# Layer norm, sliding-window attention with sink keys, and quantized feed-forward layer

A Trainium2 kernel in raw Bass, and a series of changes to it. Each change is traced through the code, then its result is given.

The kernel walks 16 batches with 4 key-value groups each, 64 units in all, and every engine runs its own instruction stream, ordered only by semaphores. For a unit, PE fills `BANK_Q` with the queries of four heads, and ACT and DVE split them into high and low fp16 halves in `Qs`, step 0 in the first 128 columns and eight steps of 28 queries per head after it. `scores` multiplies each step with 64 keys (4 sinks and a window of 60) into `BANK_S`, and DVE, Pool and ACT mask, shift, exponentiate and normalise the rows. `p_transpose` and `pv` turn the probabilities and multiply them with the values, and the output projection and the quantized feed-forward layer follow. PSUM banks are shared between stages, so semaphore counts also keep two engines out of one bank.

## The inputs

The reference program's inputs, by name, type and shape:

~~~text
L0_attn_x: float32 [16, 256, 256]
L0_attn_wq: float32 [2048, 256]
L0_attn_wk: float32 [512, 256]
L0_attn_wv: float32 [512, 256]
L0_attn_wo: float32 [256, 2048]
L0_ffn_weight: float32 [256, 256]
L0_ffn_bias: float32 [256]
~~~

## The kernel

This version passes the check below. Parts that the changes do not touch are left out, as marked.

~~~python
from contextlib import ExitStack
import concourse.bass as bass
from concourse import mybir
F32 = mybir.dt.float32
F16 = mybir.dt.float16
BF16 = mybir.dt.bfloat16
I32 = mybir.dt.int32
ALU = mybir.AluOpType
ACT = mybir.ActivationFunctionType
AX = mybir.AxisListType
B, T, D = 16, 256, 256
H, KV, HD = 16, 4, 128
NT = 9
STEP, WIN, KEYS = 28, 32, 64
P_UP = 32768.0
MAGIC = 12582912.0
NU = B * KV
FIRST = 7
CHUNKS = [(0, 8), (8, 9)]
PAIRS = [(0, 0), (0, 1), (1, 0)]
BANK_Q = (0, 1)
BANK_S = (2, 3)
BANK_PT = 2
BANK_F = 3
BANK_O = (4, 5)
BANK_KV = 6
BANK_OUT = 7
KV_TILE = ((0, 0), (1, 0), (1, 1), (0, 1))
def q0_of(s):
    return 0 if s == 0 else STEP * s + 4
def step_rows(s):
    return 4 * (q0_of(s + 1) - q0_of(s))
def output_pieces(j):
    out = []
    for s in range(NT):
        c0, c1 = max(q0_of(s), 128 * j), min(q0_of(s + 1), 128 * j + 128)
        if c0 < c1:
            out.append((s, c0, c1))
    return out
def build(nc, x_d, wq_d, wk_d, wv_d, wo_d, wf_d, bias_d, mask_d, idh_d, idb_d, idf_d, out_d):
    with ExitStack() as ctx:
        def sb(name, shape, dt):
            return ctx.enter_context(nc.sbuf_tensor(name, shape, dt))
        def sem(name):
            return ctx.enter_context(nc.semaphore(name))
        X = sb("X", [128, 2 * B, D], F32)
# ... lines 47 to 71 left out
        osc = sb("osc", [128, 1], F32)
        ft = sb("ft", [128, 8], F32)
        cst = sb("cst", [128, 4], F32)
        st = sb("st", [128, 2, 2, 6], F32)
        mv = sb("mv", [128, 2, 2, 2], F32)
        rs = sb("rs", [128, 2, 2, 2], F32)
        xn = sb("xn", [128, 2, D], F32)
        xhl = sb("xhl", [128, 2, 2, D], F16)
        xT = sb("xT", [128, 2, 2, 2, T], F16)
        Qs = sb("Qs", [128, 2, 2, 4 * T], F16)
        Kw = sb("Kw", [128, 2, KV, 2, 8, KEYS], F16)
        Vn = sb("Vn", [128, 2, 2, 512], F16)
        VW0 = sb("VW0", [128, 8, 2, 512], F16)
        VW = [VW0[:, :, :, :],
              big[:, :, :].rearrange("p g n -> p (g n)").bitcast(F16).rearrange("p (w l n) -> p w l n", w=8, l=2)]
        Sm = sb("Sm", [128, 2, NT, KEYS], F32)
        mx = sb("mx", [128, 2, NT], F32)
        sm = sb("sm", [128, 2, NT], F32)
        sg = sb("sg", [128, 2, NT], F32)
        rr = sb("rr", [128, 2, NT], F32)
        E = sb("E", [128, 2, NT, KEYS], F32)
        Pn = small[:, :, 0:NT * KEYS].rearrange("p u (s k) -> p u s k", k=KEYS)
        PP = sb("PP", [128, 2, NT, 2, KEYS], F16)
        PT = sb("PT", [128, 2, 1024], F16)
        OT = pool16[:, 0:4096].rearrange("p (u l h t) -> p u l h t", u=2, l=2, h=4)
# ... lines 97 to 106 left out
        kept = nc.dram_tensor("values", (2, T, 2, 512), F16).ap()
        ps = ctx.enter_context(nc.psum_tensor("ps", [128, 8, 512], F32))
        banks = [ps[:, i, :] for i in range(8)]
        def half(i, dt):
            return banks[i].bitcast(dt)
# ... lines 112 to 123 left out
        ft_ps, fm_ps = sem("ft_ps"), sem("fm_ps")
        out_last_ps = [[sem(f"out_last_ps{g}{t}") for t in range(2)] for g in range(KV)]
        ln_h = sem("ln_h")
        k_h, v_h, q_h, expd = sem("k_h"), sem("v_h"), sem("q_h"), sem("expd")
        p_h, o_h = sem("p_h"), sem("o_h")
        f_t = sem("f_t")
        cst_ok, ln_st, ln_xn, xt_ok = sem("cst_ok"), sem("ln_st"), sem("ln_xn"), sem("xt_ok")
        osc_ok, esc_ok = sem("osc_ok"), sem("esc_ok")
        k_l, v_l, q_l = sem("k_l"), sem("v_l"), sem("q_l")
        qs_h, qs_l = sem("qs_h"), sem("qs_l")
        s_m, s_mx, p_r = sem("s_m"), sem("s_mx"), sem("p_r")
        pt_ok, o_l = sem("pt_ok"), sem("o_l")
        f_x2, f_st, f_xn, f_s, f_xr, f_xq = (sem("f_x2"), sem("f_st"), sem("f_xn"), sem("f_s"),
                                             sem("f_xr"), sem("f_xq"))
        f_y, f_z, wf_s = sem("f_y"), sem("f_z"), sem("wf_s")
        z_ok, ld_z = sem("z_ok"), sem("ld_z")
        ln_rs, ln_l, s_d, p_n, p_l = (sem("ln_rs"), sem("ln_l"), sem("s_d"),
                                            sem("p_n"), sem("p_l"))
        f_d, f_n, f_pk = sem("f_d"), sem("f_n"), sem("f_pk")
        f_rs, f_o, f_xb = sem("f_rs"), sem("f_o"), sem("f_xb")
        TILES = ["k", "v"] + [f"q{g}" for g in range(KV)] + [f"o{g}" for g in range(KV)]
        SCALES = {"q0": 0, "q1": 1, "q2": 2, "q3": 3, "k": 4, "v": 5, "o": 6}
        SUMS_ORDER = ("k", "q0", "v", "q1", "q2", "q3", "o")
        SCALE_OPS = 3
# ... lines 148 to 152 left out
        def w_tile(name):
            if name[0] == "o":
                return wo32[:, int(name[1]), :].rearrange("p (h d) -> p h d", h=4)
            if name[0] == "q":
                return big[:, int(name[1]), :].rearrange("p (k r) -> p k r", k=2)
            return small[:, "kv".index(name), :].rearrange("p (k r) -> p k r", k=2)
        def w_loaded(name):
            return {"k": ld_k, "v": ld_v}.get(name) or (ld_o if name[0] == "o" else ld_q)[int(name[1])]
# ... lines 161 to 169 left out
        def all_sums(name):
            return banks[BANK_OUT if name == "o" else BANK_O[1]][:, SCALES[name]:SCALES[name] + 1]
        x_v = x_d.rearrange("b (t p) d -> b p t d", p=128)
        out_v = out_d.rearrange("b (t p) d -> b p t d", p=128)
        wk_v = wk_d.rearrange("(k p) r -> p k r", p=128)
        wv_v = wv_d.rearrange("(k p) r -> p k r", p=128)
        wq_v = wq_d.rearrange("(k p) (g r) -> g p k r", p=128, g=KV)
        wo_v = wo_d.rearrange("(g h p) d -> g p h d", p=128, g=KV)
        b_v = bass.AP(bias_d.tensor, bias_d.offset, [[0, 128], [1, D]])
        def q_views(p, f):
            src = bass.AP(ps, 512 * BANK_Q[f] + 32, [[4096, 128], [256, 2], [STEP, NT - 1], [1, STEP]])
            dst = [bass.AP(Qs, (p * 2 + l) * 4 * T + 128 + 2 * STEP * f, [[16 * T, 128], [STEP, 2], [4 * STEP, NT - 1], [1, STEP]])
                   for l in range(2)]
            return src, dst
        def q_first_views(p):
            src = bass.AP(ps, 512 * BANK_Q[0], [[4096, 128], [256, 4], [1, 32]])
            return src, [Qs[:, p, l, 0:128].rearrange("p (h q) -> p h q", h=4) for l in range(2)]
        def k_bank(b, f):
            return BANK_F if (b, f) == (0, 0) else BANK_KV
        def k_views(b, f):
            src = bass.AP(ps, 512 * k_bank(b, f), [[4096, 128], [256, 2], [STEP, 8], [1, KEYS - 4]])
            snk = bass.AP(ps, 512 * k_bank(b, f), [[4096, 128], [256, 2], [0, 8], [1, 4]])
            return src, snk, [Kw[:, b % 2, 2 * f:2 * f + 2, l] for l in range(2)]
        def v_bank(b, t):
            return {(0, 1): BANK_OUT, (1, 1): BANK_F}.get((b, t), BANK_KV)
        def o_bank(u, j):
            return (BANK_Q if u in (NU - 3, NU - 1) else BANK_O)[j]
        def o_view(u, j):
            return banks[o_bank(u, j)][:, :].rearrange("p (h q) -> p h q", h=4), slice(128 * j, 128 * j + 128)
        def out_view(b, t):
            if b == B - 1:
                return banks[(BANK_OUT, BANK_F)[t]][:, 0:256]
            return banks[BANK_OUT][:, t * 256:t * 256 + 256]
        def xq_view(b, t):
            bank = {B - 2: BANK_PT, B - 1: (BANK_KV, BANK_O[0])[t]}.get(b, BANK_F)
            return half(bank, BF16)[:, 0:512].rearrange("p (k t) -> p k t", k=2)[:, :, t * 128:t * 128 + 128]
        def fm_view(b, t):
            bank = {B - 3: BANK_O[0], B - 2: BANK_PT, B - 1: (BANK_KV, BANK_O[0])[t]}.get(b, BANK_F)
            return banks[bank][:, t * 256:t * 256 + 256]
        def pt_bank(u):
            return BANK_KV if u in (NU - 4, NU - 3, NU - 1) else BANK_PT
        def at(lag, t):
            return (t - lag) // KV if t >= lag and (t - lag) % KV == 0 and (t - lag) // KV < B else None
        block = ctx.enter_context(nc.Block())
        @block.sync
        def _(sp):
            def load_x(b):
                sp.dma_start(X[:, 2 * b:2 * b + 2, :], x_v[b]).then_inc(ld_x[b], 16)
            def v_windows(b):
# ... lines 219 to 233 left out
                for i in range(2):
                    for ls, row in ((slice(0, 2), 0), (slice(0, 1), 64)):
# ... lines 236 to 239 left out
                        sp.dma_start(to[row:row + 4], sinks).then_inc(vw[i][p], 16)
                        sp.dma_start(to[row + 4:row + KEYS], keys).then_inc(vw[i][p], 16)
            def store(b):
                p = b % 2
                sp.wait_ge(f_o, 2 * b + 2 if b < B - 3 else B - 3 + b + 1)
                sp.dma_start(out_v[b], yo[:, p]).then_inc(out[p], 16)
            load_x(0)
            sp.dma_start(w_tile("k"), wk_v).then_inc(ld_k, 16)
            sp.dma_start(idh[:, :], idh_d).then_inc(ld_idh, 16)
            sp.dma_start(w_tile("q0"), wq_v[0]).then_inc(ld_q[0], 16)
            sp.dma_start(w_tile("v"), wv_v).then_inc(ld_v, 16)
# ... lines 251 to 280 left out
        def _(pe):
            def scale_sums(name):
                if name == "k":
                    pe.wait_ge(cst_ok, 3)
                else:
                    pe.wait_ge(w_s[SUMS_ORDER[SUMS_ORDER.index(name) - 1]], 1)
                if name == "o":
                    pe.wait_ge(v_l, 2)
                n = KV if name == "o" else 1
                pe.wait_ge(w_am[name], n)
                for c in range(SCALES[name], SCALES[name] + n):
                    a = pe.matmul(all_sums(name), small_ones[:, :], am[:, c:c + 1], start=(c == SCALES[name]), stop=(c == SCALES[name] + n - 1))
                a.then_inc(w_all[name], 1)
            def x_transpose(b):
                pe.wait_ge(ln_l, b + 1)
                if b:
                    pe.wait_ge(s_m, 2 if b == 1 else 4 * (b - 1))
                v = half(BANK_F, F16).rearrange("p (k l t) -> p k l t", k=2, l=2)
                for k in range(2):
                    for l in range(2):
                        for t in range(2):
                            a = pe.transpose(v[:, k, l, t * 128:t * 128 + 128], xhl[:, t, l, k * 128:k * 128 + 128], idh[:, :])
                a.then_inc(xt_ps, 1)
# ... lines 304 to 315 left out
            def v_fill(b, t):
                if b == 0:
                    pe.wait_ge(w_l["v"], 2)
                n = 0
                for k in range(2):
                    for xl, wl in PAIRS:
                        n += 1
                        a = pe.matmul(banks[v_bank(b, t)][:, :], xT[:, b % 2, k, xl, t * 128:t * 128 + 128], WvT[:, k, wl, :],
                                      start=(n == 1), stop=(n == 6))
                a.then_inc(v_ps, 1)
            def q_fill(u, f):
                b, g = divmod(u, KV)
                if u:
                    pe.wait_ge(q_l, 2 * (u - 1) + f + 1)
                    pe.wait_ge(qs_l, u)
                if b == 0:
                    pe.wait_ge(w_l[f"q{g}"], f + 1)
                if f == 0 and g == 0:
                    pe.wait_ge(xt_ok, b + 1)
                if f == 0 and u == 10:
                    pe.wait_ge(wf_s, 14)
                for j in range(2):
                    h = 4 * g + 2 * f + j
                    n = 0
                    for k in range(2):
                        for wl, xl in PAIRS:
                            n += 1
                            a = pe.matmul(banks[BANK_Q[f]][:, j * 256:j * 256 + 256], WqT[:, k, wl, h * 128:h * 128 + 128],
                                          xT[:, b % 2, k, xl, :], start=(n == 1), stop=(n == 6))
                a.then_inc(q_ps, 1)
            def scores(u):
                b, g = divmod(u, KV)
                p = u % 2
                pe.wait_ge(q_l, 2 * u + 2)
                pe.wait_ge(qs_l, u + 1)
                if g in (0, 2):
                    pe.wait_ge(k_l, 2 * b + g // 2 + 1)
                for c, (s0, s1) in enumerate(CHUNKS):
                    if u >= NU - 2:
                        pe.wait_ge(pt_ok, NU - 4)
                        pe.wait_ge(s_m, u)
                        if c == 1 and u == NU - 2:
                            f_free(u - 1)
                    elif c == 0 and u > 1:
                        pe.wait_ge(pt_ok, u - 1)
                    elif u == 1:
                        pe.wait_ge(s_m, 1)
                    if c == 1 and u == 0:
                        pe.wait_ge(k_l, 1)
                    if c == 1 and 0 < u < NU - 2:
                        f_free(u - 1)
                    for s in range(s0, s1):
                        w = max(s - 1, 0)
                        rows = step_rows(s)
                        for n, (ql, kl) in enumerate(PAIRS):
                            a = pe.matmul(banks[BANK_S[c]][0:rows, (s - s0) * KEYS:(s - s0 + 1) * KEYS],
                                          Qs[:, p, ql, 4 * q0_of(s):4 * q0_of(s) + rows], Kw[:, b % 2, g, kl, w, :],
                                          start=(n == 0), stop=(n == 2))
                    a.then_inc(s_ps, 1)
            def f_free(t):
                b, g = divmod(t, KV)
                if t == 1:
                    pe.wait_ge(xt_ok, 2)
                elif t == 2:
                    pe.wait_ge(v_l, 4)
                elif t == 8:
                    pe.wait_ge(wf_s, 13)
                elif g == 3 and b + 2 < B:
                    pe.wait_ge(xt_ok, b + 3)
                elif at(9, t) is not None:
                    pe.wait_ge(f_t, at(9, t) + 1)
                elif at(10, t) is not None and t < NU - 2:
                    pe.wait_ge(f_y, 2 * at(10, t) + 2)
            def kv_fill(t):
                b, g = divmod(t, KV)
                if g == 0:
                    pe.wait_ge(xt_ok, b + 2)
                pe.wait_ge(k_l if g < 2 else v_l, 2 * b + (2, 3, 3, 4)[g])
                kind, n = KV_TILE[g]
                (v_fill if kind else k_fill)(b + 1, n)
            def p_transpose(u):
                p = u % 2
                pe.wait_ge(p_l, u + 1)
                if u == NU - 4:
                    pe.wait_ge(k_l, 2 * B)
                elif u == NU - 3:
                    pe.wait_ge(pt_ok, u)
                elif u == NU - 1:
                    pe.wait_ge(pt_ok, u - 1)
                else:
                    pe.wait_ge(s_m, u + 2)
                v = half(pt_bank(u), F16).rearrange("p (h q) -> p h q", h=4)
                for s in range(NT):
                    rows = step_rows(s)
                    a = pe.transpose(v[:, :, q0_of(s):q0_of(s + 1)], PP[0:rows, p, s].rearrange("p l k -> p (l k)"),
                                     idh[0:rows, 0:rows])
                a.then_inc(pt_ps, 1)
            def pv(u, j):
                b, g = divmod(u, KV)
                if j == 0:
                    pe.wait_ge(pt_ok, u + 1)
                    if g == 0 and b < 2:
                        pe.wait_ge(z_ok, 1) if b == 0 else pe.wait_ge(ld_z, 16)
                if g == 0:
                    pe.wait_ge(vw[j][b % 2], 64 * (b // 2 + 1))
                if u == NU - 3:
                    pe.wait_ge(q_l, 2 * (NU - 1) + j + 1)
                    pe.wait_ge(qs_l, NU)
                elif u > NU - 3:
                    pe.wait_ge(o_l, 2 * u + j - 3)
                    if u == NU - 2 and j == 0:
                        pe.wait_ge(f_y, 2 * (B - 2))
                elif u:
                    pe.wait_ge(o_l, 2 * u + j - 1)
                elif j == 1:
                    pe.wait_ge(w_s["q3"], 1)
                for s, c0, c1 in output_pieces(j):
                    w = max(s - 1, 0)
                    o = banks[o_bank(u, j)][:, :].rearrange("p (h q) -> p h q", h=4)[:, :, c0 - 128 * j:c1 - 128 * j]
                    pt = PT[:, u % 2].rearrange("p (h q) -> p h q", h=4)[:, :, c0:c1]
                    pe.matmul(o, VW[b % 2][:, w, 0, g * 128:g * 128 + 128], pt, start=True, stop=False)
                    a = pe.matmul(o, VW[b % 2][:, w, 1, g * 128:g * 128 + 128], pt, start=False, stop=True)
                a.then_inc(o_ps, 1)
# ... lines 439 to 456 left out
            def out_last(g, t, heads=range(4)):
                u = NU - KV + g
                pe.wait_ge(o_l, 2 * u + t + 1)
                if g == 0:
                    pe.wait_ge(f_x2, B - 1) if t == 0 else pe.wait_ge(s_m, NU)
                for h in heads:
                    for n, (ol, wl) in enumerate(PAIRS):
# ... lines 464 to 499 left out
            def ffn_last_mm(t):
                pe.wait_ge(f_t, B + t)
                for k in range(2):
                    a = pe.matmul(fm_view(B - 1, t), xqT[:, k, t * 128:t * 128 + 128], WfT[:, k, :], start=(k == 0), stop=(k == 1))
                a.then_inc(fm_ps, 1)
            def ffn_weights():
                v = half(BANK_F, BF16)[:, 0:512].rearrange("p (k o) -> p k o", k=2)
                pe.wait_ge(wf_s, 12)
                pe.wait_ge(ld_idb, 16)
                pe.wait_ge(s_m, 9)
                for k in range(2):
                    for t in range(2):
                        a = pe.transpose(v[:, k, t * 128:t * 128 + 128], wfi[:, t, k * 128:k * 128 + 128], idb[:, :])
                a.then_inc(wf_ps, 1)
                pe.wait_ge(q_l, 2 * 9 + 1)
                pe.wait_ge(qs_l, 10)
                pe.matmul(banks[0][:, 0:256], ones[:, :], diag[:, :, :].rearrange("p t o -> p (t o)"),
                          start=True, stop=True).then_inc(wf_ps, 1)
            pe.wait_ge(cst_ok, 3)
            for i in range(13):
                pe.matmul(banks[BANK_S[0]][:, i % 4 * 128:i % 4 * 128 + 128], small_ones[:, :], small_ones[:, :], start=True, stop=True)
            scale_sums("k")
            for _ in range(8):
                pe.matmul(banks[BANK_S[0]][:, 0:128], small_ones[:, :], small_ones[:, :], start=True, stop=True)
            pe.wait_ge(ld_idh, 16)
            x_transpose(0)
            scale_sums("q0")
            scale_sums("v")
            pe.wait_ge(xt_ok, 1)
            k_fill(0, 0)
            scale_sums("q1")
            q_fill(0, 0)
            q_fill(0, 1)
# ... lines 533 to 666 left out
        def _(act):
            def weight_squares(name):
                act.wait_ge(w_loaded(name), 16)
                src, hi, _, _ = w_views(name, None)
                n, c = ("o", SCALES["o"] + int(name[1])) if name[0] == "o" else (name, SCALES[name])
                act.activation(hi, src, ACT.Square, accum_out=am[:, c:c + 1]).then_inc(w_am[n], 1)
            def weight_high(name, js=(0, 1)):
                whole = len(js) == 2
                act.wait_ge(w_s["o" if name[0] == "o" else name], SCALE_OPS)
                src, hi, _, c = w_views(name, None if whole else js[0])
                act.activation(hi, src, ACT.Copy, scale=up[:, c:c + 1]).then_inc(w_h[name], len(js))
            def ln_split(b):
                act.wait_ge(ln_xn, 2 * b + 2)
                if b:
                    act.wait_ge(xt_ps, b)
                act.activation(xhl[:, :, 0, :], xn[:, :, :], ACT.Copy).then_inc(ln_h, 1)
            def k_high(b, f):
                src, snk, dst = k_views(b, f)
                act.wait_ge(k_ps, 2 * b + f + 1)
                act.activation(dst[0][:, :, :, 4:KEYS], src, ACT.Copy)
                act.activation(dst[0][:, :, :, 0:4], snk, ACT.Copy).then_inc(k_h, 1)
            def v_high(b, t):
                act.wait_ge(v_ps, 2 * b + t + 1)
                if b and t == 0:
                    act.wait_ge(vd[(b - 1) % 2], 32 * ((b - 1) // 2 + 1))
                act.activation(Vn[:, t, 0, :], banks[v_bank(b, t)][:, :], ACT.Copy).then_inc(v_h, 1)
            def q_high(u, f):
                src, dst = q_views(u % 2, f)
                act.wait_ge(q_ps, 2 * u + f + 1)
                act.activation(dst[0], src, ACT.Copy).then_inc(q_h, 1)
                if f:
                    src, dst = q_first_views(u % 2)
                    act.wait_ge(q_l, 2 * u + 1)
                    act.activation(dst[0], src, ACT.Copy).then_inc(qs_h, 1)
            def exps(u):
                p = u % 2
                act.wait_ge(s_d, u + 1)
                if u < KV:
                    act.wait_ge(esc_ok, u + 1)
                act.activation(E[:, p], Sm[:, p], ACT.Exp, scale=esc[:, u % KV:u % KV + 1]).then_inc(expd, 1)
            def x_evac(b):
                act.wait_ge(xt_ps, b + 1)
                act.activation(xT[:, b % 2].rearrange("p k l t -> p (k l t)"),
                               half(BANK_F, F16), ACT.Copy).then_inc(xt_ok, 1)
            def pt_evac(u):
                act.wait_ge(pt_ps, u + 1)
                act.activation(PT[:, u % 2], half(pt_bank(u), F16), ACT.Copy).then_inc(pt_ok, 1)
            def ffn_t_evac(b):
                act.wait_ge(ft_ps, b + 1)
                if b:
                    act.wait_ge(fm_ps, b)
                src = bass.AP(ps, 512 * (BANK_PT if b == B - 2 else BANK_F), [[4096, 128], [1, 256]]).bitcast(BF16)
                act.activation(xqT[:, :, :], src.rearrange("p (k t) -> p k t", k=2), ACT.Copy).then_inc(f_t, 1)
            def ffn_last_t_evac(t):
                act.wait_ge(ft_ps, B + t)
                if t == 0:
                    act.wait_ge(fm_ps, B - 1)
                act.activation(xqT[:, :, t * 128:t * 128 + 128], xq_view(B - 1, t), ACT.Copy).then_inc(f_t, 1)
            def ffn_centre():
                act.wait_ge(f_st, 4 * (B - 1))
                for t in range(2):
                    act.activation(xn2[:, t, :], X[:, 2 * (B - 2) + t, :], ACT.Identity, bias=mv2[:, t, 0:1], scale=-1.0).then_inc(f_d, 1)
            def ffn_scaled():
                act.wait_ge(f_rs, 2 * (B - 1))
                act.wait_ge(f_d, 2)
                for t in range(2):
                    act.activation(xr[:, t, :], xn2[:, t, :], ACT.Copy, scale=rs2[:, t, 0:1]).then_inc(f_n, 1)
            def last_centre(t):
                act.wait_ge(f_st, 4 * (B - 1) + 2 * t + 2)
                act.wait_ge(f_n, 2)
                act.activation(xn2[:, t, :], X[:, 2 * (B - 1) + t, :], ACT.Identity, bias=mv2[:, t, 0:1], scale=-1.0).then_inc(f_d, 1)
            def last_scaled(t):
                act.wait_ge(f_rs, 2 * (B + t))
                act.wait_ge(f_d, 3 + t)
                act.wait_ge(f_xq, B - 1)
                act.activation(xr[:, t, :], xn2[:, t, :], ACT.Copy, scale=rs2[:, t, 0:1]).then_inc(f_n, 1)
            def p_high(u):
                p = u % 2
                act.wait_ge(p_n, u + 1)
                if u > 1:
                    act.wait_ge(pt_ps, u - 1)
                act.activation(PP[:, p, :, 0, :], Pn[:, p], ACT.Copy).then_inc(p_h, 1)
            def o_high(u, j):
                src, cols = o_view(u, j)
# ... lines 751 to 756 left out
                elif j == 0 and u > 1:
                    act.wait_ge(out_ps, u - 1)
                act.activation(OT[:, u % 2, 0, :, cols], src, ACT.Copy, scale=1.0 / P_UP).then_inc(o_h, 1)
            weight_squares("k")
            ln_split(0)
# ... lines 762 to 900 left out
        def _(dve):
            def ln_stats(b):
                p = b % 2
                dve.wait_ge(ld_x[b], 16)
                for t in range(2):
                    dve.bn_stats(st[:, p, t, :], X[:, 2 * b + t, :]).then_inc(ln_st, 1)
                    dve.wait_ge(ln_st, 4 * b + 2 * t + 1)
                    dve.bn_aggr(mv[:, p, t, :], st[:, p, t, :]).then_inc(ln_st, 1)
            def ln_norm(b):
                p = b % 2
                dve.wait_ge(ln_rs, 2 * b + 2)
                if b:
                    dve.wait_ge(ln_l, b)
                for t in range(2):
                    dve.tensor_scalar(xn[:, t, :], X[:, 2 * b + t, :], mv[:, p, t, 0:1], rs[:, p, t, 0:1],
                                      ALU.subtract, ALU.mult).then_inc(ln_xn, 1)
            def k_low(b, f):
                src, snk, dst = k_views(b, f)
                dve.wait_ge(k_h, 2 * b + f + 1)
                dve.tensor_tensor(dst[1][:, :, :, 4:KEYS], src, dst[0][:, :, :, 4:KEYS], ALU.subtract)
                dve.tensor_tensor(dst[1][:, :, :, 0:4], snk, dst[0][:, :, :, 0:4], ALU.subtract).then_inc(k_l, 1)
            def v_low(b, t):
                dve.wait_ge(v_h, 2 * b + t + 1)
                dve.tensor_tensor(Vn[:, t, 1, :], banks[v_bank(b, t)][:, :], Vn[:, t, 0, :], ALU.subtract).then_inc(v_l, 1)
            def q_low(u, f):
                src, dst = q_views(u % 2, f)
                dve.wait_ge(q_h, 2 * u + f + 1)
                if f:
                    dve.wait_ge(qs_h, u + 1)
                dve.tensor_tensor(dst[1], src, dst[0], ALU.subtract).then_inc(q_l, 1)
                if f:
                    src, dst = q_first_views(u % 2)
                    dve.tensor_tensor(dst[1], src, dst[0], ALU.subtract).then_inc(qs_l, 1)
            def s_mask(u):
                p = u % 2
                dve.wait_ge(s_ps, 2 * u + 2)
                if u == 0:
                    dve.wait_ge(ld_mask, 16)
                both = bass.AP(ps, 512 * BANK_S[0], [[4096, 128], [KEYS, NT], [1, KEYS]])
                dve.tensor_tensor(Sm[:, p], both, mask[:, :, :], ALU.add).then_inc(s_m, 1)
            def s_peak(u):
                p = u % 2
                dve.wait_ge(s_m, u + 1)
                dve.tensor_reduce(mx[:, p, :], Sm[:, p], AX.X, ALU.max).then_inc(s_mx, 1)
            def probs(u):
                p = u % 2
                dve.wait_ge(expd, u + 1)
                dve.tensor_reduce(sm[:, p, :], E[:, p], AX.X, ALU.add).then_inc(p_r, 1)
                dve.wait_ge(p_r, 3 * u + 1)
                dve.tensor_scalar(sg[:, p, :], sm[:, p, :], 1e-9, 1.0 / P_UP, ALU.max, ALU.mult).then_inc(p_r, 1)
                dve.wait_ge(p_r, 3 * u + 2)
                dve.reciprocal(rr[:, p, :], sg[:, p, :]).then_inc(p_r, 1)
            def o_low(u, j):
                src, cols = o_view(u, j)
                dve.wait_ge(o_h, 2 * u + j + 1)
                dve.scalar_tensor_tensor(OT[:, u % 2, 1, :, cols], src, 1.0 / P_UP, OT[:, u % 2, 0, :, cols],
                                         ALU.mult, ALU.subtract).then_inc(o_l, 1)
            def ffn_residual(b):
                x2 = X[:, 2 * b:2 * b + 2, :]
# ... lines 960 to 964 left out
            def ffn_stats(b):
                dve.wait_ge(f_x2, b + 1)
                for t in range(2):
                    dve.bn_stats(st2[:, t, :], X[:, 2 * b + t, :]).then_inc(f_st, 1)
                    dve.wait_ge(f_st, 4 * b + 2 * t + 1)
                    dve.bn_aggr(mv2[:, t, :], st2[:, t, :]).then_inc(f_st, 1)
            def ffn_norm(b):
                dve.wait_ge(f_rs, 2 * b + 2)
                for t in range(2):
                    dve.tensor_scalar(xn2[:, t, :], X[:, 2 * b + t, :], mv2[:, t, 0:1], rs2[:, t, 0:1],
                                      ALU.subtract, ALU.mult).then_inc(f_xn, 1)
            def ffn_peak(b):
                dve.wait_ge(f_xn, 2 * b + 2)
                dve.tensor_reduce(fx[b % 2][:, 0:2], xn2[:, :, :], AX.X, ALU.max, apply_absolute_value=True).then_inc(f_s, 1)
                dve.wait_ge(f_s, 3 * b + 1)
                dve.tensor_scalar(fx[b % 2][:, 2:4], fx[b % 2][:, 0:2], 1.0 / 127.0, 1e-12, ALU.mult, ALU.max).then_inc(f_s, 1)
                dve.wait_ge(f_s, 3 * b + 2)
                dve.reciprocal(fx[b % 2][:, 4:6], fx[b % 2][:, 2:4]).then_inc(f_s, 1)
            def ffn_scale(b):
                dve.wait_ge(f_s, 3 * b + 3)
                for t in range(2):
                    dve.tensor_scalar(xr[:, t, :], xn2[:, t, :], fx[b % 2][:, 4 + t:5 + t], MAGIC, ALU.mult, ALU.add).then_inc(f_xr, 1)
            def ffn_round(b):
                dve.wait_ge(f_xr, 2 * b + 2)
                if b:
                    dve.wait_ge(ft_ps, b)
                dve.tensor_scalar(xq[:, :, :], xr[:, :, :], MAGIC, 127.0, ALU.subtract, ALU.min).then_inc(f_xq, 1)
            def ffn_out(b):
                dve.wait_ge(fm_ps, b + 1)
# ... lines 994 to 998 left out
            def last_residual(t):
                x2 = X[:, 2 * (B - 1) + t, :]
                dve.wait_ge(out_last_ps[KV - 1][t], 1)
                dve.scalar_tensor_tensor(x2, out_view(B - 1, t), osc[:, 0:1], x2, ALU.mult, ALU.add).then_inc(f_x2, 1)
            def last_stats(t):
                dve.wait_ge(f_x2, B + t)
                dve.bn_stats(st2[:, t, :], X[:, 2 * (B - 1) + t, :]).then_inc(f_st, 1)
                dve.wait_ge(f_st, 4 * (B - 1) + 2 * t + 1)
                dve.bn_aggr(mv2[:, t, :], st2[:, t, :]).then_inc(f_st, 1)
            def ffn_turned_peak():
                dve.wait_ge(f_d, 2)
                dve.tensor_reduce(fx[B % 2][:, 0:2], xn2[:, :, :], AX.X, ALU.max, apply_absolute_value=True).then_inc(f_s, 1)
            def ffn_turned_steps():
                f, n = fx[B % 2], 3 * (B - 2)
# ... lines 1013 to 1019 left out
            def ffn_turned_scale():
                dve.wait_ge(f_s, 3 * (B - 2) + 4)
                dve.wait_ge(f_n, 2)
                for t in range(2):
                    dve.tensor_scalar(xr[:, t, :], xr[:, t, :], fx[B % 2][:, 4 + t:5 + t], MAGIC, ALU.mult, ALU.add).then_inc(f_xr, 1)
            def last_peak(t):
                dve.wait_ge(f_d, 3 + t)
                dve.tensor_reduce(fx[(B - 1) % 2][:, t:t + 1], xn2[:, t, :], AX.X, ALU.max, apply_absolute_value=True).then_inc(f_pk, 1)
            def last_step(t):
                f, n = fx[(B - 1) % 2], 3 * (B - 2) + 4 + 3 * t
# ... lines 1030 to 1036 left out
            def last_scale(t):
                dve.wait_ge(f_s, 3 * (B - 2) + 4 + 3 * (t + 1))
                dve.wait_ge(f_n, 3 + t)
                dve.tensor_scalar(xr[:, t, :], xr[:, t, :], fx[(B - 1) % 2][:, 4 + t:5 + t], MAGIC, ALU.mult, ALU.add).then_inc(f_xr, 1)
            def last_round(t):
                dve.wait_ge(f_xr, 2 * (B - 1) + t + 1)
                dve.wait_ge(ft_ps, B - 1)
                dve.tensor_scalar(xq[:, t, :], xr[:, t, :], MAGIC, 127.0, ALU.subtract, ALU.min).then_inc(f_xq, 1)
            def last_product(t):
                dve.wait_ge(fm_ps, B + t)
                dve.wait_ge(f_xq, B + t)
                dve.scalar_tensor_tensor(xr[:, t, :], fm_view(B - 1, t), fx[(B - 1) % 2][:, 2 + t:3 + t],
                                         wsrow[:, :], ALU.mult, ALU.mult).then_inc(f_y, 1)
            def last_sum(t):
                dve.wait_ge(f_y, 2 * (B - 1) + t + 1)
                dve.wait_ge(f_xb, 3 + t)
                dve.tensor_tensor(yo[:, (B - 1) % 2, t, :], yo[:, (B - 1) % 2, t, :], xr[:, t, :], ALU.subtract).then_inc(f_z, 1)
            def scale(name):
                c = SCALES[name]
# ... lines 1056 to 1059 left out
                dve.wait_ge(w_s[name], 1)
                dve.tensor_scalar(d, d, 2.0 ** 59, 2.0 ** -50, ALU.mult, ALU.max).then_inc(w_s[name], 1)
                dve.wait_ge(w_s[name], 2)
                dve.reciprocal(up[:, c:c + 1], d).then_inc(w_s[name], 1)
            def out_scale():
                dve.wait_ge(w_s["v"], 2)
                dve.wait_ge(w_s["o"], 2)
                dve.tensor_tensor(osc[:, :], dn[:, 5:6], dn[:, 6:7], ALU.mult).then_inc(osc_ok, 1)
            def exp_scale(g):
                dve.wait_ge(w_s[f"q{g}"], 2)
                dve.tensor_scalar(esc[:, g:g + 1], dn[:, g:g + 1], dn[:, 4:5], 1.0 / (HD ** 0.5), ALU.mult, ALU.mult).then_inc(esc_ok, 1)
            def weight_low(name, js=(0, 1)):
                whole = len(js) == 2
                src, hi, lo, c = w_views(name, None if whole else js[0])
                dve.wait_ge(w_h[name], js[-1] + 1)
                dve.scalar_tensor_tensor(lo, src, up[:, c:c + 1], hi, ALU.mult, ALU.subtract).then_inc(w_l[name], len(js))
            def x_evac(b):
                dve.wait_ge(xt_ps, b + 1)
                dve.tensor_copy(xT[:, b % 2].rearrange("p k l t -> p (k l t)"), half(BANK_F, F16)).then_inc(xt_ok, 1)
            def ffn_weight_scale():
                f = ft
                dve.wait_ge(ld_wf, 16)
                dve.tensor_reduce(f[:, 2:4], wf[:, :, :], AX.X, ALU.max, apply_absolute_value=True).then_inc(wf_s, 1)
                dve.wait_ge(wf_s, 1)
                dve.tensor_scalar(f[:, 2:4], f[:, 2:4], 1e-8, None, ALU.max).then_inc(wf_s, 1)
                dve.wait_ge(wf_s, 2)
                dve.tensor_scalar(f[:, 4:6], f[:, 2:4], 1.0 / 127.0, None, ALU.mult).then_inc(wf_s, 1)
# ... lines 1087 to 1094 left out
            def ffn_weight_round():
# ... lines 1096 to 1102 left out
                dve.wait_ge(wf_s, 11)
                dve.tensor_scalar(wfi[:, :, :], wfr[:, :, :], MAGIC, 127.0, ALU.subtract, ALU.min).then_inc(wf_s, 1)
            def ffn_weights():
                dve.wait_ge(wf_ps, 1)
                dve.tensor_copy(WfT[:, :, :], half(BANK_F, BF16)[:, 0:512].rearrange("p (k o) -> p k o", k=2)).then_inc(wf_s, 1)
                dve.wait_ge(wf_ps, 2)
                dve.tensor_copy(wsrow[:, :], banks[0][:, 0:256]).then_inc(wf_s, 1)
            dve.memset(cst[:, 0:2], 1e-5).then_inc(cst_ok, 1)
            dve.memset(cst[:, 2:4], -0.5).then_inc(cst_ok, 1)
            dve.memset(small_ones[:, :], 2.0 ** -10).then_inc(cst_ok, 1)
            dve.memset(ones[:, :], 1.0).then_inc(cst_ok, 1)
            dve.memset(VW[0][64:128, :, 1, :].bitcast(F32), 0.0).then_inc(z_ok, 1)
            ln_stats(0)
            ln_norm(0)
            scale("k")
            weight_low("k", (0,))
            weight_low("k", (1,))
            x_evac(0)
            scale("q0")
            ln_stats(1)
            exp_scale(0)
# ... lines 1124 to 1289 left out
        def _(pool):
# ... lines 1291 to 1296 left out
            def ln_low(b):
                pool.wait_ge(ln_h, b + 1)
                pool.tensor_tensor(xhl[:, :, 1, :], xn[:, :, :], xhl[:, :, 0, :], ALU.subtract).then_inc(ln_l, 1)
            def f_rstd(b):
                pool.wait_ge(f_st, 4 * b + 4)
                pool.tensor_tensor(rs2[:, :, 1], mv2[:, :, 1], cst[:, 0:2], ALU.add).then_inc(f_rs, 1)
                pool.wait_ge(f_rs, 2 * b + 1)
                pool.tensor_tensor(rs2[:, :, 0], rs2[:, :, 1], cst[:, 2:4], ALU.pow).then_inc(f_rs, 1)
            def s_shift(u):
                p = u % 2
                pool.wait_ge(s_mx, u + 1)
                pool.tensor_tensor(Sm[:, p], Sm[:, p], mx[:, p, :].unsqueeze(2).to_broadcast([128, NT, KEYS]),
                                   ALU.subtract).then_inc(s_d, 1)
            def p_norm(u):
                p = u % 2
# ... lines 1312 to 1318 left out
            def p_low(u):
                p = u % 2
                pool.wait_ge(p_h, u + 1)
                pool.tensor_tensor(PP[:, p, :, 1, :], Pn[:, p], PP[:, p, :, 0, :], ALU.subtract).then_inc(p_l, 1)
            def add_bias(b, to):
                pool.wait_ge(ld_b, 16)
                if b > 1:
                    pool.wait_ge(out[b % 2], 16 * (b // 2))
                return pool.tensor_tensor(yo[:, b % 2], to, brow[:, :].unsqueeze(1).to_broadcast([128, 2, D]), ALU.add)
            def ffn_store(b):
                pool.wait_ge(f_y, 2 * b + 2)
                add_bias(b, y[:, :, :]).then_inc(f_o, 1)
                pool.wait_ge(f_o, 2 * b + 1)
                pool.tensor_tensor(yo[:, b % 2], yo[:, b % 2], X[:, 2 * b:2 * b + 2, :], ALU.add).then_inc(f_o, 1)
            def add_product(b):
                pool.wait_ge(f_xb, b - (B - 3) + 1)
                pool.wait_ge(f_y, 2 * b + 2)
                pool.tensor_tensor(yo[:, b % 2], yo[:, b % 2], y[:, :, :],
                                   ALU.subtract if b == B - 2 else ALU.add).then_inc(f_o, 1)
            def residual_bias(b):
                pool.wait_ge(f_x2, b + 1)
                add_bias(b, X[:, 2 * b:2 * b + 2, :]).then_inc(f_xb, 1)
            def last_bias(t):
                pool.wait_ge(ld_b, 16)
                pool.wait_ge(f_x2, B + t)
                pool.wait_ge(out[(B - 1) % 2], 16 * ((B - 1) // 2))
                pool.tensor_tensor(yo[:, (B - 1) % 2, t, :], X[:, 2 * (B - 1) + t, :], brow[:, :], ALU.add).then_inc(f_xb, 1)
            def last_rstd(t):
# ... lines 1347 to 1350 left out
                pool.tensor_tensor(rs2[:, t:t + 1, 0], rs2[:, t:t + 1, 1], cst[:, 2:3], ALU.pow).then_inc(f_rs, 1)
            pool.wait_ge(cst_ok, 3)
            ln_rstd(0)
            ln_low(0)
# ... lines 1355 to 1409 left out
            last_bias(0)
            last_rstd(0)
            last_bias(1)
            last_rstd(1)
            add_product(B - 2)
def constants(np):
    m = np.full((128, NT, KEYS), -1.0e38, np.float32)
    for s in range(NT):
        k0 = STEP * max(s - 1, 0)
        n = step_rows(s) // 4
        for i in range(n):
            q = q0_of(s) + i
            keys = list(range(4)) + list(range(k0, k0 + 60))
            for c, k in enumerate(keys):
                if k <= q and (c < 4 or (k >= 4 and k >= q - WIN + 1)):
                    m[i:4 * n:n, s, c] = 0.0
    eye = np.eye(128, dtype=np.float32)
    return m, eye
_INS = ["L0_attn_x", "L0_attn_wq", "L0_attn_wk", "L0_attn_wv", "L0_attn_wo", "L0_ffn_weight", "L0_ffn_bias"]
def kernel(**inputs):
    import numpy as np
    import concourse.bacc as bacc
    from concourse.bass_utils import run_bass_kernel_spmd as run
    nc = bacc.Bacc("TRN2", target_bir_lowering=False, num_devices=1)
    arrays, args = {}, []
# ... lines 1435 to 1439 left out
    for name, a, dt in given:
        arrays[f"in_{name}"] = a
        args.append(nc.dram_tensor(f"in_{name}", a.shape, dt, kind="ExternalInput").ap())
    args.append(nc.dram_tensor("out_0", (B, T, D), F32, kind="ExternalOutput").ap())
# ... lines 1444 to 1447 left out
~~~

## The check

Each version is built for the chip and then run in the instruction-level simulator with its race detector on. The run must end, and the outputs must be finite and agree with the reference within bounds. A version can fail by a data race (a PSUM bank conflict among them), a semaphore race, a deadlock, NaN or inf, wrong values, a read of memory that it has not written, or a refusal by the build. The simulator fills memory that was never written with NaN and refuses most reads of bytes that still belong to an earlier tile.

## Change 1, to the kernel above

~~~diff
--- before.py
+++ after.py
@@ -366,7 +366,7 @@
                         f_free(u - 1)
                     for s in range(s0, s1):
                         w = max(s - 1, 0)
-                        rows = step_rows(s)
+                        rows = 128 if s < NT - 1 else 4 * STEP
                         for n, (ql, kl) in enumerate(PAIRS):
                             a = pe.matmul(banks[BANK_S[c]][0:rows, (s - s0) * KEYS:(s - s0 + 1) * KEYS],
                                           Qs[:, p, ql, 4 * q0_of(s):4 * q0_of(s) + rows], Kw[:, b % 2, g, kl, w, :],
@@ -516,8 +516,8 @@
                 pe.matmul(banks[0][:, 0:256], ones[:, :], diag[:, :, :].rearrange("p t o -> p (t o)"),
                           start=True, stop=True).then_inc(wf_ps, 1)
             pe.wait_ge(cst_ok, 3)
-            for i in range(13):
-                pe.matmul(banks[BANK_S[0]][:, i % 4 * 128:i % 4 * 128 + 128], small_ones[:, :], small_ones[:, :], start=True, stop=True)
+            for _ in range(13):
+                pe.matmul(banks[BANK_S[0]][:, 0:128], small_ones[:, :], small_ones[:, :], start=True, stop=True)
             scale_sums("k")
             for _ in range(8):
                 pe.matmul(banks[BANK_S[0]][:, 0:128], small_ones[:, :], small_ones[:, :], start=True, stop=True)
~~~

The change makes the score matmuls of every step but the last write 128 rows, and narrows the thirteen opening matmuls to columns 0:128 of `BANK_S[0]`. Two things are to be checked: whether the wider `Qs` slices stay inside columns already written for that unit, and whether every row and column of `BANK_S` that `s_mask` reads has been written before its first read.

Step 0 reads `Qs` columns 0 to 127, and step s after it starts at 128 + 112(s - 1). Steps 1 to 7 now reach 16 columns into the next step: step 7 reads 800 to 927, step 8 reads 912 to 1023. `scores` waits for `q_l` at `2 * u + 2` and `qs_l` at `u + 1`, so all 1024 columns of both halves are written. The extra rows 112 to 127 keep `-1.0e38` in `m`, and `PP[0:rows, p, s]` never transposes them.

`s_mask` reads nine slots of 64 columns: all of bank 2 and columns 0:64 of bank 3. Steps 0 to 7 write 8 x 64 columns on 128 rows, the whole of bank 2. Step 8 writes rows 0 to 111 of its slot; rows 112 to 127 were written earlier by `x_transpose(0)`, whose eight transposes fill bank 3. That call stands ahead of `q_fill(0, 0)`, on whose result `scores(0)` waits. Matmuls complete in program order (the Trainium skill, "PSUM — Partial Sum Buffer"), so `s_ps` at 2 covers both.

Verdict: it passes the check.

Result: the version passed the check.

## Change 2, to the kernel above

~~~diff
--- before.py
+++ after.py
@@ -696,7 +696,6 @@
                 act.activation(dst[0], src, ACT.Copy).then_inc(q_h, 1)
                 if f:
                     src, dst = q_first_views(u % 2)
-                    act.wait_ge(q_l, 2 * u + 1)
                     act.activation(dst[0], src, ACT.Copy).then_inc(qs_h, 1)
             def exps(u):
                 p = u % 2
@@ -925,11 +924,10 @@
             def q_low(u, f):
                 src, dst = q_views(u % 2, f)
                 dve.wait_ge(q_h, 2 * u + f + 1)
-                if f:
-                    dve.wait_ge(qs_h, u + 1)
                 dve.tensor_tensor(dst[1], src, dst[0], ALU.subtract).then_inc(q_l, 1)
                 if f:
                     src, dst = q_first_views(u % 2)
+                    dve.wait_ge(qs_h, u + 1)
                     dve.tensor_tensor(dst[1], src, dst[0], ALU.subtract).then_inc(qs_l, 1)
             def s_mask(u):
                 p = u % 2
~~~

The change drops ACT's wait on `q_l` before the first-step copy in `q_high`, and moves DVE's wait on `qs_h` in `q_low` behind the `f == 1` subtraction. Two things are to be checked: whether ACT's `q_first_views` read and `q_low(u, 0)` are kept apart in `BANK_Q[0]`, and whether that same read and the `q_low(u, 1)` subtraction are kept apart in `BANK_Q[1]`.

`q_low(u, 0)` on DVE waits for `q_h` at `2 * u + 1` and reads `BANK_Q[0]`. On ACT, that count is raised by the `f == 0` copy; next in `q_high` come the `f == 1` copy and then the first-step copy, which reads heads 0 and 1 from bank 0. ACT's remaining wait there is `q_ps` at `2 * u + 2`. `q_fill(u, 1)` raises it; its waits on `q_l` and `qs_l` ask for counts of unit u - 1, and for unit 0 it has neither wait. So ACT can reach the first-step copy while `q_low(u, 0)` still reads bank 0, and two engines may not read one bank and quadrant together.

In `BANK_Q[1]`, the first-step copy reads heads 2 and 3, while the first `q_low(u, 1)` subtraction waits only for `q_h` at `2 * u + 2`, raised before that copy. This pair is open as well. DVE's FIFO holds `q_low(u, 0)` in front of `q_low(u, 1)`, so the pair in bank 0 is met first, and the version has a data race.

Verdict: it fails with a data race.

Result: the version failed with a data race.

~~~text
PsumBankConflict: PSUM bank conflict (core 0): Activation READ(ps) and the earlier DVE READ(ps) both use PSUM bank 0, partitions 0-31, and nothing orders them: the earlier instruction is DVE instruction #37 and engine Activation is only synchronized with DVE instructions through #33. Two engines may not access one 2048-byte PSUM bank within the same 32-partition quadrant at the same time, reads included and whether or not their bytes overlap (here partitions 0-127 on DVE and 0-127 on Activation): the bank is one single-ported RAM per partition and the hardware does not arbitrate. On trn2 the NEFF runs to completion and NRT reports TRAINIUM_NC_ERROR_TYPE_PSUM_COLLISION (NRT_EXEC_COMPLETED_WITH_ERR, code 1004), a colliding read can return corrupted data and a colliding Activation or DVE write is mostly dropped; measured for every pairing of a PE write, an Activation read or write and a DVE read or write in one block, clean across quadrants and across banks. Order the two with a semaphore wait, or put them on different banks. (neuron-cc's scheduler fences such pairs, in a pass concourse does not run; Tile serializes the accesses to each PSUM bank.)
[cut]
~~~

## Change 3, to the kernel above

~~~diff
--- before.py
+++ after.py
@@ -28,8 +28,6 @@
 KV_TILE = ((0, 0), (1, 0), (1, 1), (0, 1))
 def q0_of(s):
     return 0 if s == 0 else STEP * s + 4
-def step_rows(s):
-    return 4 * (q0_of(s + 1) - q0_of(s))
 def output_pieces(j):
     out = []
     for s in range(NT):
@@ -78,7 +76,7 @@
         xn = sb("xn", [128, 2, D], F32)
         xhl = sb("xhl", [128, 2, 2, D], F16)
         xT = sb("xT", [128, 2, 2, 2, T], F16)
-        Qs = sb("Qs", [128, 2, 2, 4 * T], F16)
+        Qs = sb("Qs", [128, 2, 2, NT * 128], F16)
         Kw = sb("Kw", [128, 2, KV, 2, 8, KEYS], F16)
         Vn = sb("Vn", [128, 2, 2, 512], F16)
         VW0 = sb("VW0", [128, 8, 2, 512], F16)
@@ -130,7 +128,6 @@
         cst_ok, ln_st, ln_xn, xt_ok = sem("cst_ok"), sem("ln_st"), sem("ln_xn"), sem("xt_ok")
         osc_ok, esc_ok = sem("osc_ok"), sem("esc_ok")
         k_l, v_l, q_l = sem("k_l"), sem("v_l"), sem("q_l")
-        qs_h, qs_l = sem("qs_h"), sem("qs_l")
         s_m, s_mx, p_r = sem("s_m"), sem("s_mx"), sem("p_r")
         pt_ok, o_l = sem("pt_ok"), sem("o_l")
         f_x2, f_st, f_xn, f_s, f_xr, f_xq = (sem("f_x2"), sem("f_st"), sem("f_xn"), sem("f_s"),
@@ -177,13 +174,10 @@
         wo_v = wo_d.rearrange("(g h p) d -> g p h d", p=128, g=KV)
         b_v = bass.AP(bias_d.tensor, bias_d.offset, [[0, 128], [1, D]])
         def q_views(p, f):
-            src = bass.AP(ps, 512 * BANK_Q[f] + 32, [[4096, 128], [256, 2], [STEP, NT - 1], [1, STEP]])
-            dst = [bass.AP(Qs, (p * 2 + l) * 4 * T + 128 + 2 * STEP * f, [[16 * T, 128], [STEP, 2], [4 * STEP, NT - 1], [1, STEP]])
+            src = bass.AP(ps, 512 * BANK_Q[f], [[4096, 128], [256, 2], [STEP, NT], [1, 32]])
+            dst = [bass.AP(Qs, ((p * 2 + l) * NT * 128) + 64 * f, [[4 * NT * 128, 128], [32, 2], [128, NT], [1, 32]])
                    for l in range(2)]
             return src, dst
-        def q_first_views(p):
-            src = bass.AP(ps, 512 * BANK_Q[0], [[4096, 128], [256, 4], [1, 32]])
-            return src, [Qs[:, p, l, 0:128].rearrange("p (h q) -> p h q", h=4) for l in range(2)]
         def k_bank(b, f):
             return BANK_F if (b, f) == (0, 0) else BANK_KV
         def k_views(b, f):
@@ -327,7 +321,6 @@
                 b, g = divmod(u, KV)
                 if u:
                     pe.wait_ge(q_l, 2 * (u - 1) + f + 1)
-                    pe.wait_ge(qs_l, u)
                 if b == 0:
                     pe.wait_ge(w_l[f"q{g}"], f + 1)
                 if f == 0 and g == 0:
@@ -347,7 +340,6 @@
                 b, g = divmod(u, KV)
                 p = u % 2
                 pe.wait_ge(q_l, 2 * u + 2)
-                pe.wait_ge(qs_l, u + 1)
                 if g in (0, 2):
                     pe.wait_ge(k_l, 2 * b + g // 2 + 1)
                 for c, (s0, s1) in enumerate(CHUNKS):
@@ -366,10 +358,9 @@
                         f_free(u - 1)
                     for s in range(s0, s1):
                         w = max(s - 1, 0)
-                        rows = step_rows(s)
                         for n, (ql, kl) in enumerate(PAIRS):
-                            a = pe.matmul(banks[BANK_S[c]][0:rows, (s - s0) * KEYS:(s - s0 + 1) * KEYS],
-                                          Qs[:, p, ql, 4 * q0_of(s):4 * q0_of(s) + rows], Kw[:, b % 2, g, kl, w, :],
+                            a = pe.matmul(banks[BANK_S[c]][:, (s - s0) * KEYS:(s - s0 + 1) * KEYS],
+                                          Qs[:, p, ql, s * 128:s * 128 + 128], Kw[:, b % 2, g, kl, w, :],
                                           start=(n == 0), stop=(n == 2))
                     a.then_inc(s_ps, 1)
             def f_free(t):
@@ -405,10 +396,8 @@
                 else:
                     pe.wait_ge(s_m, u + 2)
                 v = half(pt_bank(u), F16).rearrange("p (h q) -> p h q", h=4)
-                for s in range(NT):
-                    rows = step_rows(s)
-                    a = pe.transpose(v[:, :, q0_of(s):q0_of(s + 1)], PP[0:rows, p, s].rearrange("p l k -> p (l k)"),
-                                     idh[0:rows, 0:rows])
+                for s in reversed(range(NT)):
+                    a = pe.transpose(v[:, :, STEP * s:STEP * s + 32], PP[:, p, s].rearrange("p l k -> p (l k)"), idh[:, :])
                 a.then_inc(pt_ps, 1)
             def pv(u, j):
                 b, g = divmod(u, KV)
@@ -420,7 +409,6 @@
                     pe.wait_ge(vw[j][b % 2], 64 * (b // 2 + 1))
                 if u == NU - 3:
                     pe.wait_ge(q_l, 2 * (NU - 1) + j + 1)
-                    pe.wait_ge(qs_l, NU)
                 elif u > NU - 3:
                     pe.wait_ge(o_l, 2 * u + j - 3)
                     if u == NU - 2 and j == 0:
@@ -512,7 +500,6 @@
                         a = pe.transpose(v[:, k, t * 128:t * 128 + 128], wfi[:, t, k * 128:k * 128 + 128], idb[:, :])
                 a.then_inc(wf_ps, 1)
                 pe.wait_ge(q_l, 2 * 9 + 1)
-                pe.wait_ge(qs_l, 10)
                 pe.matmul(banks[0][:, 0:256], ones[:, :], diag[:, :, :].rearrange("p t o -> p (t o)"),
                           start=True, stop=True).then_inc(wf_ps, 1)
             pe.wait_ge(cst_ok, 3)
@@ -694,10 +681,6 @@
                 src, dst = q_views(u % 2, f)
                 act.wait_ge(q_ps, 2 * u + f + 1)
                 act.activation(dst[0], src, ACT.Copy).then_inc(q_h, 1)
-                if f:
-                    src, dst = q_first_views(u % 2)
-                    act.wait_ge(q_l, 2 * u + 1)
-                    act.activation(dst[0], src, ACT.Copy).then_inc(qs_h, 1)
             def exps(u):
                 p = u % 2
                 act.wait_ge(s_d, u + 1)
@@ -925,12 +908,7 @@
             def q_low(u, f):
                 src, dst = q_views(u % 2, f)
                 dve.wait_ge(q_h, 2 * u + f + 1)
-                if f:
-                    dve.wait_ge(qs_h, u + 1)
                 dve.tensor_tensor(dst[1], src, dst[0], ALU.subtract).then_inc(q_l, 1)
-                if f:
-                    src, dst = q_first_views(u % 2)
-                    dve.tensor_tensor(dst[1], src, dst[0], ALU.subtract).then_inc(qs_l, 1)
             def s_mask(u):
                 p = u % 2
                 dve.wait_ge(s_ps, 2 * u + 2)
@@ -1416,13 +1394,12 @@
     m = np.full((128, NT, KEYS), -1.0e38, np.float32)
     for s in range(NT):
         k0 = STEP * max(s - 1, 0)
-        n = step_rows(s) // 4
-        for i in range(n):
-            q = q0_of(s) + i
+        for i in range(32):
+            q = STEP * s + i
             keys = list(range(4)) + list(range(k0, k0 + 60))
             for c, k in enumerate(keys):
                 if k <= q and (c < 4 or (k >= 4 and k >= q - WIN + 1)):
-                    m[i:4 * n:n, s, c] = 0.0
+                    m[i::32, s, c] = 0.0
     eye = np.eye(128, dtype=np.float32)
     return m, eye
 _INS = ["L0_attn_x", "L0_attn_wq", "L0_attn_wk", "L0_attn_wv", "L0_attn_wo", "L0_ffn_weight", "L0_ffn_bias"]
~~~

The change gives each step 32 queries per head in a 128-column `Qs` slot, removes `q_first_views`, `qs_h` and `qs_l`, and transposes full tiles in reverse step order. Two things are to be checked: whether each overlapped query column in `p_transpose` ends with the step whose keys cover its window, and whether the remaining `q_l` waits order every access to `Qs` and `BANK_Q`.

Step s now holds queries 28s to 28s + 31, and from step 1 on its window keys run from 28(s - 1) to 28s + 31. From step 2 on, its first three queries lack the oldest keys of their windows. Columns 28s to 28s + 3 are also the last four of step s - 1, whose keys reach 28s + 3. `for s in reversed(range(NT))` writes step s first and step s - 1 over it, and PE completes in program order. Each column so ends with the step that `output_pieces` assigns to it, from `q0_of(s)` on, which is 28s + 4 after step 0.

`q_views(p, f)` reads only `BANK_Q[f]` and fills 64 columns of each of nine 128-column slots. DVE reads that bank behind `q_h` at `2 * u + f + 1`, which ACT's read of it raised. `q_fill(u, f)` waits for `q_l` at `2 * (u - 1) + f + 1`, so both reads are over. `scores` waits for `q_l` at `2 * u + 2`: both low pieces are written, and through `q_h` both high ones. `pv` at `NU - 3` waits for `2 * (NU - 1) + j + 1`, the last read of queries in bank j, and `ffn_weights` writes bank 0 behind `q_l` at 19, the last read of unit 9's queries there.

Verdict: it passes the check.

Result: the version passed the check.

## Change 4, to the kernel above

~~~diff
--- before.py
+++ after.py
@@ -347,7 +347,6 @@
                 b, g = divmod(u, KV)
                 p = u % 2
                 pe.wait_ge(q_l, 2 * u + 2)
-                pe.wait_ge(qs_l, u + 1)
                 if g in (0, 2):
                     pe.wait_ge(k_l, 2 * b + g // 2 + 1)
                 for c, (s0, s1) in enumerate(CHUNKS):
~~~

The change removes the wait on `qs_l` at the start of `scores`, leaving the wait on `q_l` at `2 * u + 2`. Two things are to be checked: whether the step 0 matmuls read `Qs[:, p, 1, 0:128]` only after DVE's second subtraction in `q_low` has written it, and whether they read `Qs[:, p, 0, 0:128]` only after ACT's copy counted by `qs_h`.

`q_low(u, 1)` issues two subtractions. The first writes low-half columns from 128 on and raises `q_l` to `2 * u + 2`. The second writes `Qs[:, p, 1, 0:128]` and raises only `qs_l`, to `u + 1`.

Step 0 in `scores` reads `Qs[:, p, ql, 0:128]`, and the third entry of `PAIRS`, (1, 0), selects the low half. PE's wait on `q_l` is met when the first subtraction completes. For unit 0 that is `q_l` at 2 while `qs_l` is still 0, so PE may read the low half while DVE has yet to write it. The `k_l` wait counts subtractions into `Kw`; no wait left in `scores` counts the second subtraction.

The high half is written by ACT's copy, which raises `qs_h`. `q_low(u, 1)` waits for `qs_h` at `u + 1` before its first subtraction, so `q_l` at `2 * u + 2` carries that order to PE. The high half is safe; the low half of step 0 is read without order against its write, a data race.

Verdict: it fails with a data race.

Result: the version failed with a data race.

~~~text
RaceCondition: Single-core race (core 0)
READ(Qs) without proper synchronization with prior op WRITE(Qs) which is DVE instruction #39, but this READ is only synchronized with DVE instructions through #38.
Prior Instruction I-10635 : DVE TensorTensor out=[dt.float16@Qs_set+1024:[[4096, 128], [1, 128]]] in=[dt.float32@ps_set:[[4096, 128], [256, 4], [1, 32]], dt.float16@Qs_set:[[4096, 128], [1, 128]]] op=AluOpType.subtract  update:S[qs_l]++1
Current Instruction I-478 :  PE Matmult out=[dt.float32@ps_set+1024:[[4096, 128], [1, 64]]] in=[dt.float16@Kw_set:[[8192, 128], [1, 64]], dt.float16@Qs_set+1024:[[4096, 128], [1, 128]]] start_tensor_calc=False stop_tensor_calc=True tile_size=(128, 128) tile_position=(0, 0) 
~~~

## Change 5, on top of change 3

~~~diff
--- before.py
+++ after.py
@@ -16,6 +16,9 @@
 MAGIC = 12582912.0
 NU = B * KV
 FIRST = 7
+STEPS = [*range(1, NT), 0]
+SEEN = 36
+SCORES = (NT - 1) * KEYS + SEEN
 CHUNKS = [(0, 8), (8, 9)]
 PAIRS = [(0, 0), (0, 1), (1, 0)]
 BANK_Q = (0, 1)
@@ -503,11 +506,7 @@
                 pe.matmul(banks[0][:, 0:256], ones[:, :], diag[:, :, :].rearrange("p t o -> p (t o)"),
                           start=True, stop=True).then_inc(wf_ps, 1)
             pe.wait_ge(cst_ok, 3)
-            for i in range(13):
-                pe.matmul(banks[BANK_S[0]][:, i % 4 * 128:i % 4 * 128 + 128], small_ones[:, :], small_ones[:, :], start=True, stop=True)
             scale_sums("k")
-            for _ in range(8):
-                pe.matmul(banks[BANK_S[0]][:, 0:128], small_ones[:, :], small_ones[:, :], start=True, stop=True)
             pe.wait_ge(ld_idh, 16)
             x_transpose(0)
             scale_sums("q0")
~~~

The change removes the two groups of opening matmuls into `BANK_S[0]` around `scale_sums("k")` and defines `STEPS`, `SEEN` and `SCORES`, which the shown code does not use. Two things are to be checked: whether `scores` itself writes every row and column of `BANK_S` that `s_mask` reads, and whether no other instruction depends on the removed matmuls' data or order.

In the version it starts from, `scores` writes `banks[BANK_S[c]][:, (s - s0) * KEYS:(s - s0 + 1) * KEYS]`, all 128 rows. Chunk (0, 8) fills 8 x 64 = 512 columns, the whole of bank 2, and chunk (8, 9) fills columns 0:64 of bank 3. Each slot's first product has `start=(n == 0)`, so it overwrites and needs nothing in place. `s_mask` reads nine slots of 64 columns behind `s_ps` at `2 * u + 2`, and each chunk raises `s_ps` once. For unit 0 all 576 columns are therefore written before the first read.

The removed loops carry no `then_inc`, so no count that any engine waits for changes. They read `small_ones` and wrote bank 2 alone. `scale_sums("k")` writes `BANK_O[1]`, bank 5, and has its own wait on `cst_ok` at 3; `x_transpose(0)` writes bank 3. The `pe.wait_ge(cst_ok, 3)` in front stays. `STEPS` uses `NT`, `SEEN` is 36, and `SCORES` uses `NT`, `KEYS` and `SEEN`, each defined above its use.

Verdict: it passes the check.

Result: the version passed the check.

## Change 6, on top of change 3

~~~diff
--- before.py
+++ after.py
@@ -28,6 +28,8 @@
 KV_TILE = ((0, 0), (1, 0), (1, 1), (0, 1))
 def q0_of(s):
     return 0 if s == 0 else STEP * s + 4
+def step_rows(s):
+    return 4 * (q0_of(s + 1) - q0_of(s))
 def output_pieces(j):
     out = []
     for s in range(NT):
@@ -358,9 +360,10 @@
                         f_free(u - 1)
                     for s in range(s0, s1):
                         w = max(s - 1, 0)
+                        rows = step_rows(s)
                         for n, (ql, kl) in enumerate(PAIRS):
-                            a = pe.matmul(banks[BANK_S[c]][:, (s - s0) * KEYS:(s - s0 + 1) * KEYS],
-                                          Qs[:, p, ql, s * 128:s * 128 + 128], Kw[:, b % 2, g, kl, w, :],
+                            a = pe.matmul(banks[BANK_S[c]][0:rows, (s - s0) * KEYS:(s - s0 + 1) * KEYS],
+                                          Qs[:, p, ql, 4 * q0_of(s):4 * q0_of(s) + rows], Kw[:, b % 2, g, kl, w, :],
                                           start=(n == 0), stop=(n == 2))
                     a.then_inc(s_ps, 1)
             def f_free(t):
@@ -396,8 +399,10 @@
                 else:
                     pe.wait_ge(s_m, u + 2)
                 v = half(pt_bank(u), F16).rearrange("p (h q) -> p h q", h=4)
-                for s in reversed(range(NT)):
-                    a = pe.transpose(v[:, :, STEP * s:STEP * s + 32], PP[:, p, s].rearrange("p l k -> p (l k)"), idh[:, :])
+                for s in range(NT):
+                    rows = step_rows(s)
+                    a = pe.transpose(v[:, :, q0_of(s):q0_of(s + 1)], PP[0:rows, p, s].rearrange("p l k -> p (l k)"),
+                                     idh[0:rows, 0:rows])
                 a.then_inc(pt_ps, 1)
             def pv(u, j):
                 b, g = divmod(u, KV)
@@ -1394,12 +1399,13 @@
     m = np.full((128, NT, KEYS), -1.0e38, np.float32)
     for s in range(NT):
         k0 = STEP * max(s - 1, 0)
-        for i in range(32):
-            q = STEP * s + i
+        n = step_rows(s) // 4
+        for i in range(n):
+            q = q0_of(s) + i
             keys = list(range(4)) + list(range(k0, k0 + 60))
             for c, k in enumerate(keys):
                 if k <= q and (c < 4 or (k >= 4 and k >= q - WIN + 1)):
-                    m[i::32, s, c] = 0.0
+                    m[i:4 * n:n, s, c] = 0.0
     eye = np.eye(128, dtype=np.float32)
     return m, eye
 _INS = ["L0_attn_x", "L0_attn_wq", "L0_attn_wk", "L0_attn_wv", "L0_attn_wo", "L0_ffn_weight", "L0_ffn_bias"]
~~~

The change restores `step_rows` in `scores`, `p_transpose` and `constants`, reading queries at `4 * q0_of(s)`, while `q_views` and the shape of `Qs` stay as they were. Two things are to be checked: whether the `Qs` columns that `scores` reads hold the queries of step `s` in the expected order, and whether the rows past `step_rows(s)` that `s_mask` reads have been written.

`q_views` in the version it starts from gives each step a slot of 128 columns: head h and query 28s + i lie at 128s + 32h + i. Step 0 reads columns 0 to 127 and matches its slot. Step 1 reads from `4 * q0_of(1)` = 128 on, 112 columns, while `constants` and `p_transpose` take row r as head r // 28 and query 32 + r % 28. Row 0 should be head 0, query 32, and receives query 28. Row 28 should be head 1, query 32, and receives head 0, query 56. Step 8 starts at 912, which is 7 x 128 + 16, so its row 0 receives query 212 from slot 7 in place of query 228. The masks and the transposed columns belong to other queries than the scores do.

The rows from 112 on are written: the thirteen opening matmuls cover columns 0 to 511 of bank 2 on 128 rows, and `x_transpose(0)` fills bank 3. They stay masked and `PP[0:rows, p, s]` skips them. Every read is finite and ordered, but attention from query 32 on is computed with wrong queries.

Verdict: it gives wrong values.

Result: the version gave wrong values.

~~~text
output 0 (16, 256, 256): relative error 6.072e-01 (under 2e-2 is asked for); farthest at (0, 195, 240): 54.911338806152344 for -0.3305843472480774
~~~

## Change 7, on top of change 5

~~~diff
--- before.py
+++ after.py
@@ -359,11 +359,12 @@
                         pe.wait_ge(k_l, 1)
                     if c == 1 and 0 < u < NU - 2:
                         f_free(u - 1)
-                    for s in range(s0, s1):
-                        w = max(s - 1, 0)
+                    for i in range(s0, s1):
+                        s = STEPS[i]
+                        w, keys = max(s - 1, 0), KEYS if s else SEEN
                         for n, (ql, kl) in enumerate(PAIRS):
-                            a = pe.matmul(banks[BANK_S[c]][:, (s - s0) * KEYS:(s - s0 + 1) * KEYS],
-                                          Qs[:, p, ql, s * 128:s * 128 + 128], Kw[:, b % 2, g, kl, w, :],
+                            a = pe.matmul(banks[BANK_S[c]][:, (i - s0) * KEYS:(i - s0) * KEYS + keys],
+                                          Qs[:, p, ql, s * 128:s * 128 + 128], Kw[:, b % 2, g, kl, w, 0:keys],
                                           start=(n == 0), stop=(n == 2))
                     a.then_inc(s_ps, 1)
             def f_free(t):
@@ -400,7 +401,7 @@
                     pe.wait_ge(s_m, u + 2)
                 v = half(pt_bank(u), F16).rearrange("p (h q) -> p h q", h=4)
                 for s in reversed(range(NT)):
-                    a = pe.transpose(v[:, :, STEP * s:STEP * s + 32], PP[:, p, s].rearrange("p l k -> p (l k)"), idh[:, :])
+                    a = pe.transpose(v[:, :, STEP * s:STEP * s + 32], PP[:, p, STEPS.index(s)].rearrange("p l k -> p (l k)"), idh[:, :])
                 a.then_inc(pt_ps, 1)
             def pv(u, j):
                 b, g = divmod(u, KV)
@@ -506,7 +507,11 @@
                 pe.matmul(banks[0][:, 0:256], ones[:, :], diag[:, :, :].rearrange("p t o -> p (t o)"),
                           start=True, stop=True).then_inc(wf_ps, 1)
             pe.wait_ge(cst_ok, 3)
+            for _ in range(13):
+                pe.matmul(banks[BANK_S[0]][:, 0:128], small_ones[:, :], small_ones[:, :], start=True, stop=True)
             scale_sums("k")
+            for _ in range(8):
+                pe.matmul(banks[BANK_S[0]][:, 0:128], small_ones[:, :], small_ones[:, :], start=True, stop=True)
             pe.wait_ge(ld_idh, 16)
             x_transpose(0)
             scale_sums("q0")
@@ -918,6 +923,8 @@
             def s_peak(u):
                 p = u % 2
                 dve.wait_ge(s_m, u + 1)
+                if u == 0:
+                    dve.wait_ge(cst_ok, 5)
                 dve.tensor_reduce(mx[:, p, :], Sm[:, p], AX.X, ALU.max).then_inc(s_mx, 1)
             def probs(u):
                 p = u % 2
@@ -1088,6 +1095,7 @@
             dve.memset(cst[:, 2:4], -0.5).then_inc(cst_ok, 1)
             dve.memset(small_ones[:, :], 2.0 ** -10).then_inc(cst_ok, 1)
             dve.memset(ones[:, :], 1.0).then_inc(cst_ok, 1)
+            dve.memset(Sm[:, :, NT - 1, SEEN:KEYS], -1.0e38).then_inc(cst_ok, 1)
             dve.memset(VW[0][64:128, :, 1, :].bitcast(F32), 0.0).then_inc(z_ok, 1)
             ln_stats(0)
             ln_norm(0)
@@ -1398,7 +1406,7 @@
             keys = list(range(4)) + list(range(k0, k0 + 60))
             for c, k in enumerate(keys):
                 if k <= q and (c < 4 or (k >= 4 and k >= q - WIN + 1)):
-                    m[i::32, s, c] = 0.0
+                    m[i::32, STEPS.index(s), c] = 0.0
     eye = np.eye(128, dtype=np.float32)
     return m, eye
 _INS = ["L0_attn_x", "L0_attn_wq", "L0_attn_wk", "L0_attn_wv", "L0_attn_wo", "L0_ffn_weight", "L0_ffn_bias"]
~~~

The change places step 0 in the last score slot with `SEEN` keys, presets the tail of that slot in `Sm`, and restores opening matmuls into `BANK_S[0]`. Two things are to be checked: whether columns `SEEN:KEYS` of `BANK_S[1]`, read by `s_mask`, hold written values that the mask suppresses, and whether the memset of `Sm` and the write by `s_mask` are properly ordered.

`STEPS` runs 1 to 8 and then 0, so chunk (0, 8) fills bank 2 and chunk (8, 9) writes step 0 into columns 0:36 of bank 3. `s_mask` reads columns 0:64 there. Columns 36:64 were written by `x_transpose(0)`, which fills bank 3 ahead of `q_fill(0, 0)`, on whose result `scores(0)` waits. In step 0, column c from 36 on is key c - 4, at least 32, while queries end at 31. So `m` keeps `-1.0e38` there in slot `STEPS.index(0)` = 8, and `Exp` gives 0 after the shift. `p_transpose` looks up the same index.

The memset of `Sm` and `s_mask` both run on DVE, a strict FIFO (the Trainium skill, "PSUM — Partial Sum Buffer"). `ln_stats(0)`, printed right after the memsets, waits for `ln_st` at 1, raised by a `bn_stats` queued behind this one. `s_mask(0)` comes later in the queue and waits for `s_ps` at 2, which PE raises after waiting for DVE's `q_low` results. Five memsets raise `cst_ok`, so the wait at 5 in `s_peak` is met once this memset has completed, and `s_peak(0)` reads `Sm` after both writes. Either order of the two writes would also leave values there that `Exp` turns into 0.

Verdict: it passes the check.

Result: the version passed the check.
